# A change to a kernel

A Trainium2 kernel in Tile for eight cores. Each change is traced through the code before it is run; then its result is given, and at the end why.

## The inputs

From the reference program:

~~~python
kernel_name = 'mk_macaron_d1_jaxref_r8_90b18b'
~~~

The reference program's inputs, by name, type and shape, before any split over the cores:

~~~text
L0_attn_x: bfloat16 [4, 1024, 128]
L0_attn_w_qkv: bfloat16 [384, 128]
L0_attn_w_proj: bfloat16 [128, 128]
L0_attn_b_proj: bfloat16 [128]
L0_attn_rel_bias_table: bfloat16 [32, 16]
L0_ffn_ln1_w: bfloat16 [128]
L0_ffn_ln1_b: bfloat16 [128]
L0_ffn_w_qkv: bfloat16 [128, 384]
L0_ffn_w_proj: bfloat16 [128, 128]
L0_ffn_ln2_w: bfloat16 [128]
L0_ffn_ln2_b: bfloat16 [128]
L0_ffn_gate_w: bfloat16 [128, 8]
L0_ffn_gate_b: bfloat16 [8]
L0_ffn_w1: bfloat16 [8, 128, 512]
L0_ffn_w2: bfloat16 [8, 512, 128]
~~~

## The kernel

This version passes the check below.

~~~python
import heapq
from contextlib import ExitStack
import ml_dtypes
import numpy as np
import concourse.bass as bass
import concourse.tile as tile
from concourse import mybir
F32 = mybir.dt.float32
F16 = mybir.dt.float16
BF = mybir.dt.bfloat16
I32 = mybir.dt.int32
U32 = mybir.dt.uint32
ALU = mybir.AluOpType
ACTF = mybir.ActivationFunctionType
AX = mybir.AxisListType
EPS = 1e-5
GELU_K = 0.7978845608028654
SCALE = 8.0 ** -0.5
SHIFT_FFN = 45.0
L_MIN, L_MAX = 1e-26, 1e28
GROUPS = [list(range(8))]
BOUNDS = [0, 1, 2, 3, 4, 5, 6, 7, 8, 12, 16, 23, 32, 46, 64, 91]
def input_shard_spec():
    return {}
def _tables():
    onehots = []
    for o in range(3):
        rel = 383 - 128 * o - np.arange(512)
        a = np.abs(rel)
        buck = np.zeros(512, np.int64)
        for k, lo in enumerate(BOUNDS):
            buck[a >= lo] = k
        buck = buck + np.where(rel > 0, 16, 0)
        onehots.append((buck[None, :] == np.arange(32)[:, None]).astype(np.float32))
    onehot = np.stack(onehots, 1)
    sgn = np.zeros((8, 5), np.float32)
    for c in range(8):
        w0 = min(max(c - 1, 0), 5)
        for i in range(5):
            sgn[c, i] = 1.0 if (w0 + 3 + i) % 8 > c else 0.0
    masks = np.repeat(np.arange(128)[:, None] // 8 == np.arange(16)[None, :], 128, axis=1).astype(np.float16)
    iota8 = np.tile(np.arange(8, dtype=np.float32)[None, :], (128, 1))
    rel = np.arange(2048) - 1023
    buck = np.zeros(2048, np.int64)
    for k, lo in enumerate(BOUNDS):
        buck[np.abs(rel) >= lo] = k
    buck = buck + np.where(rel > 0, 16, 0)
    wide = (buck[None, :] == np.arange(32)[:, None]).astype(np.float32)
    return wide, onehot.astype(ml_dtypes.bfloat16), sgn, masks, iota8
class Engine:
    def __init__(self, engine, now, fixed, per_elem):
        self.engine, self.now, self.fixed, self.per_elem, self.free = engine, now, fixed, per_elem, 0.0
    def __getattr__(self, name):
        op = getattr(self.engine, name)
        def call(dst, *args, **kw):
            n = 1
            for d in dst.shape[1:]:
                n *= d
            self.free = max(self.free, self.now[0]) + self.fixed + n * self.per_elem
            return op(dst, *args, **kw)
        return call
    def done(self, latency=0.2):
        return max(self.free - self.now[0], 0.0) + latency
def kernel(tc, ins, outs):
    nc = tc.nc
    now = [0.0]
    S, G, SY = nc.scalar, nc.gpsimd, nc.sync
    V = Engine(nc.vector, now, 0.14, 0.00052)
    T = Engine(nc.tensor, now, 0.02, 0.00051)
    act = Engine(nc.scalar, now, 0.051, 0.000834)
    out = outs[0]
    x_d = ins["L0_attn_x"]
    wide_np, onehot_np, sgn_np, masks_np, iota_np = _tables()
    pid = nc.partition_id()
    off = (pid + 6) // 7 + pid // 7
    w0 = pid - off
    es = ExitStack()
    with es:
        cp = es.enter_context(tc.sbuf_pool(name="const", bufs=1))
        wk = es.enter_context(tc.sbuf_pool(name="work", bufs=3))
        ps = es.enter_context(tc.psum_pool(name="ps", bufs=1))
        dr = es.enter_context(tc.tile_pool(name="dram", bufs=1, space=bass.MemoryType.DRAM))
        main_pool = tc.sbuf_pool(name="main", bufs=1)
        mp = main_pool.__enter__()
        def st(n):
            return ps.tile([128, n, 512], F32, name=f"st{n}", tag=f"st{n}", bufs=3 - n)
        queue, rank = [], [0]
        held = []
        def misc(shape=(128, 512), dt=F32):
            mine = rank[0]
            queue.append(mine)
            while min(queue) < mine or (len(held) > 2 and (held[-3] is None or held[-3] > now[0])):
                yield 0.1
            queue.remove(mine)
            held.append(None)
            return ps.tile(list(shape), dt, name="misc", tag="misc", bufs=3), len(held) - 1
        def release(n, engine=None):
            held[n] = max((engine or V).free, now[0]) + 0.1
        xr = x_d[:, :, :].flatten_outer_dims().rearrange("(b n p) d -> p b n d", p=128, n=8)
        xown = cp.tile([128, 4, 128], BF, name="xown")
        SY.dma_start(out=xown[:, 0:1, :], in_=xr[:, 0:1, bass.ds(pid, 1), :].squeeze(2))
        id16 = cp.tile([128, 128], F16, name="id16")
        S.dma_start(out=id16[:], in_=nc.inline_tensor(np.eye(128, dtype=np.float16), name="identc")[:, :])
        SY.dma_start(out=xown[:, 1:4, :], in_=xr[:, 1:4, bass.ds(pid, 1), :].squeeze(2))
        wqkv = cp.tile([128, 384], BF, name="wqkv")
        S.dma_start(out=wqkv[:], in_=ins["L0_ffn_w_qkv"][:, :])
        idbf = cp.tile([128, 128], BF, name="idbf")
        fl16 = cp.tile([128, 128], F16, name="fl16")
        zeros = cp.tile([128, 144], BF, name="zeros")
        V.memset(zeros[:], 0.0)
        mhalf = cp.tile([128, 8], F32, name="mhalf")
        V.memset(mhalf[:], -0.5)
        warm = cp.tile([128, 8], F32, name="warm")
        S.activation(warm[:], mhalf[:], ACTF.Exp)
        def col(name):
            tb = cp.tile([128, 1], BF, name=name + "_b")
            S.dma_start(out=tb[:], in_=ins[name][:].rearrange("(p o) -> p o", o=1))
            tf = cp.tile([128, 1], F32, name=name + "_f")
            S.copy(tf[:], tb[:])
            return tf
        ln1w, ln1b = col("L0_ffn_ln1_w"), col("L0_ffn_ln1_b")
        masks = cp.tile([128, 16, 128], F16, name="masks")
        S.dma_start(out=masks[:], in_=nc.inline_tensor(masks_np, name="masksc")[:, :].rearrange("p (h q) -> p h q", h=16))
        vaug, kT = {}, {}
        for b in range(4):
            vaug["f", b] = mp.tile([128, 8, 16, 9], F16, name=f"vaf{b}")
            vaug["m", b] = mp.tile([128, 8, 16, 9], BF, name=f"vam{b}")
            for k in "fm":
                kT[k, b] = mp.tile([128, 1024], F16, name=f"kT{k}{b}")
            V.memset(vaug["f", b][:, :, :, 8:9], 1.0)
            V.memset(vaug["m", b][:, 0:3, :, 8:9], 1.0)
        qz = [mp.tile([128, 16, 128], F16, name=f"qz{b}") for b in range(4)]
        lall = cp.tile([128, 12, 16], F32, name="lall")
        W = {}
        after = []
        def late(**kw):
            d = SY.dma_start(**kw)
            tc.add_manual_dep(d.ins, after[3].ins.name, mybir.DependencyInfo(mybir.DependencyClass.Sync, mybir.DependencyReason.DATA))
        def row(name, n=128):
            tb = cp.tile([128, n], BF, name=name + "_r")
            late(out=tb[:], in_=ins[name][:].partition_broadcast(128))
            return tb
        def load_weights():
            W["proj"] = cp.tile([128, 128], BF, name="wproj")
            late(out=W["proj"][:], in_=ins["L0_ffn_w_proj"][:, :])
            W["w2row"], W["b2row"] = row("L0_ffn_ln2_w"), row("L0_ffn_ln2_b")
            W["gw"] = cp.tile([128, 8], BF, name="gw")
            late(out=W["gw"][:], in_=ins["L0_ffn_gate_w"][:, :])
            W["gb"] = row("L0_ffn_gate_b", 8)
            W["iota8"] = cp.tile([128, 8], F32, name="iota8")
            late(out=W["iota8"][:], in_=nc.inline_tensor(iota_np, name="iotac")[:, :])
            W["w1"] = cp.tile([128, 8, 512], BF, name="w1")
            late(out=W["w1"][:], in_=ins["L0_ffn_w1"][:, :, :].rearrange("e d h -> d e h"))
            W["w2"] = cp.tile([128, 4, 8, 128], BF, name="w2")
            for c in range(4):
                late(out=W["w2"][:, c], in_=ins["L0_ffn_w2"][:, c * 128:(c + 1) * 128, :].rearrange("e p d -> p e d"))
        def load_tables():
            W["tb"] = tb = cp.tile([32, 16], BF, name="tb")
            late(out=tb[:], in_=ins["L0_attn_rel_bias_table"][:, :])
            ohf = cp.tile([32, 512], BF, name="ohf")
            late(out=ohf[:], in_=nc.inline_tensor(onehot_np, name="onehotc")[:, bass.ds(off, 1), :].squeeze(1))
            wa = cp.tile([128, 3, 128], BF, name="wa")
            late(out=wa[:], in_=ins["L0_attn_w_qkv"][:, :].rearrange("(n p) d -> p n d", p=128))
            wpa = cp.tile([128, 128], BF, name="wpa")
            late(out=wpa[:], in_=ins["L0_attn_w_proj"][:, :])
            W["bp"] = row("L0_attn_b_proj")
            tfar = cp.tile([128, 2, 16], BF, name="tfar")
            late(out=tfar[:, 0, :], in_=ins["L0_attn_rel_bias_table"][15, :].partition_broadcast(128))
            late(out=tfar[:, 1, :], in_=ins["L0_attn_rel_bias_table"][31, :].partition_broadcast(128))
            sg = cp.tile([128, 5], F32, name="sg")
            late(out=sg[:], in_=nc.inline_tensor(sgn_np, name="sgnc")[bass.ds(pid, 1), :].squeeze(0).partition_broadcast(128))
            late(out=fl16[:], in_=nc.inline_tensor(np.eye(128, dtype=np.float16)[:, ::-1].copy(), name="flipc")[:, :])
            G.tensor_copy(idbf[:], id16[:])
            yield 18.0
            line = cp.tile([16, 512], BF, name="line")
            p, hn = yield from misc()
            T.matmul(p[0:16, :], tb[:], ohf[:], start=True, stop=True)
            yield T.done()
            act.activation(line[:], p[0:16, :], ACTF.Exp)
            release(hn, act)
            lined = dr.tile([16, 512], BF, name="lined")
            SY.dma_start(out=lined[:], in_=line[:])
            W["ebt"] = mp.tile([128, 16, 384], BF, name="ebt")
            lbase = lined[:]
            SY.dma_start(out=W["ebt"][:], in_=bass.AP(lbase.tensor, lbase.offset, [(1, 128), (512, 16), (1, 384)]))
            yield 1.0
            efar = cp.tile([128, 2, 16], F32, name="efar")
            act.activation(efar[:], tfar[:], ACTF.Exp)
            nsg = cp.tile([128, 5], F32, name="nsg")
            V.tensor_scalar(nsg[:], sg[:], -1.0, 1.0, ALU.mult, ALU.add)
            W["farf"] = farf = cp.tile([128, 5, 16], F32, name="farf")
            for n in range(5):
                V.tensor_scalar(farf[:, n, :], efar[:, 0, :], nsg[:, n:n + 1], None, ALU.mult)
                V.scalar_tensor_tensor(farf[:, n, :], efar[:, 1, :], sg[:, n:n + 1], farf[:, n, :], ALU.mult, ALU.add)
            for b in range(4):
                V.tensor_copy(vaug["m", b][:, 3:8, :, 8:9], farf[:].unsqueeze(3))
            yield 1.0
            W["waT"] = cp.tile([128, 3, 128], BF, name="waT")
            p, hn = yield from misc((128, 1024), BF)
            for i in range(3):
                T.transpose(p[:, i * 128:(i + 1) * 128], wa[:, i, :], idbf[:])
            T.transpose(p[:, 384:512], wpa[:], idbf[:])
            yield T.done()
            V.tensor_copy(W["waT"][:], p[:, 0:384].rearrange("p (n d) -> p n d", n=3))
            W["wpaT"] = cp.tile([128, 128], BF, name="wpaT")
            V.tensor_copy(W["wpaT"][:], p[:, 384:512])
            release(hn)
        def rpow(w, n):
            r = wk.tile([128, n], F32, name="rs_d", tag=f"rs_d{n}")
            G.tensor_tensor(r[:], w, mhalf[:, 0:n], ALU.pow)
            return r
        def stats(src, n):
            st6 = wk.tile([128, n, 6], F32, name="st6", tag=f"st6_{n}")
            mv = wk.tile([128, n, 2], F32, name="mv", tag=f"mv_{n}")
            for i in range(n):
                V.bn_stats(st6[:, i, :], src[:, i, :])
            for i in range(n):
                V.bn_aggr(mv[:, i, :], st6[:, i, :])
            return mv
        def double_rs(mv, n):
            w = wk.tile([128, 2 * n], F32, name="rs_w", tag=f"rs_w{n}")
            V.tensor_scalar(w[:, 0:n], mv[:, :, 1], EPS, None, ALU.add)
            V.tensor_scalar(w[:, n:2 * n], mv[:, :, 1], 1.0 + EPS, EPS * EPS, ALU.mult, ALU.add)
            return rpow(w[:], 2 * n)
        def norm1(dst, src, m, rs):
            V.tensor_scalar(dst, src, m, rs, ALU.subtract, ALU.mult)
        def tp(dst, src, w=None, b=None):
            p, hn = yield from misc((128, 1024), F16)
            T.transpose(p[:, 0:128], src, id16[:])
            yield T.done()
            if w is None:
                after.append(V.tensor_copy(dst, p[:, 0:128]))
            else:
                after.append(V.tensor_scalar(dst, p[:, 0:128], w[:], b[:], ALU.mult, ALU.add))
            release(hn)
        def q_proj(b, wq, xT):
            p, hn = yield from misc()
            T.matmul(p[:, 0:128], wq, xT, start=True, stop=True)
            yield T.done()
            q16 = wk.tile([128, 1, 128], F16, name="q16")
            V.tensor_copy(q16[:, 0, :], p[:, 0:128])
            release(hn)
            for i in range(2):
                V.tensor_tensor(qz[b][:, 8 * i:8 * i + 8, :], q16[:].to_broadcast([128, 8, 128]), masks[:, 8 * i:8 * i + 8, :], ALU.mult)
        def kv(b, kind, wk_, wv, blocks, far=None, fast=False):
            va = vaug[kind, b]
            for i in range(2):
                p, hn = yield from misc()
                for n in range(4):
                    T.matmul(p[:, n * 128:(n + 1) * 128], wk_, blocks[4 * i + n], start=True, stop=True)
                yield T.done()
                (act.copy if fast else V.tensor_copy)(kT[kind, b][:, i * 512:(i + 1) * 512], p[:])
                release(hn, act if fast else V)
                p, hn = yield from misc()
                for n in range(4):
                    T.matmul(p[:, n * 128:(n + 1) * 128], blocks[4 * i + n], wv, start=True, stop=True)
                yield T.done()
                src = p[:].rearrange("p (n h d) -> p n h d", n=4, h=16)
                lo = 4 if far is None else (3 if i == 0 else 0)
                if lo:
                    V.tensor_copy(va[:, 4 * i:4 * i + lo, :, 0:8], src[:, 0:lo])
                if lo < 4:
                    f0 = 4 * i + lo - 3
                    V.tensor_tensor(va[:, 4 * i + lo:4 * i + 4, :, 0:8], src[:, lo:4],
                                    far[:, f0:f0 + 4 - lo, :].unsqueeze(3).to_broadcast([128, 4 - lo, 16, 8]), ALU.mult)
                release(hn)
                yield V.done()
        def project(o, w, resid, dst):
            oT = wk.tile([128, 128], F16, name="oT")
            yield from tp(oT[:], o[:])
            yield V.done()
            p, hn = yield from misc()
            T.matmul(p[:, 0:128], oT[:], w, start=True, stop=True)
            yield T.done()
            V.tensor_tensor(dst, p[:, 0:128], resid, ALU.add)
            release(hn)
        def moe(z, xcur, xnew):
            mv = stats(z[:].unsqueeze(1), 1)
            ve = wk.tile([128, 1], F32, name="rs_ve")
            V.tensor_scalar(ve[:], mv[:, :, 1], EPS, None, ALU.add)
            rs = rpow(ve[:], 1)
            x2 = wk.tile([128, 128], F32, name="x2a")
            V.scalar_tensor_tensor(x2[:], z[:], mv[:, 0, 0:1], W["w2row"][:], ALU.subtract, ALU.mult)
            G.tensor_scalar(xnew[:], z[:], 0.5, 1.0, ALU.mult, ALU.mult)
            G.tensor_tensor(xnew[:], xnew[:], xcur, ALU.add)
            yield V.done(0.5)
            xh = wk.tile([128, 128], F16, name="xh2")
            V.scalar_tensor_tensor(xh[:], x2[:], rs[:], W["b2row"][:], ALU.mult, ALU.add)
            yield V.done()
            x2T = wk.tile([128, 128], F16, name="x2T")
            yield from tp(x2T[:], xh[:])
            yield V.done()
            p, hn = yield from misc()
            T.matmul(p[:, 0:8], x2T[:], W["gw"][:], start=True, stop=True)
            yield T.done()
            lg = wk.tile([128, 8], F32, name="lg")
            V.tensor_tensor(lg[:], p[:, 0:8], W["gb"][:], ALU.add)
            release(hn)
            oh = wk.tile([128, 8], F32, name="oh")
            ohq = wk.tile([128, 8], F32, name="ohq")
            m8 = wk.tile([128, 8], F32, name="m8")
            i8 = wk.tile([128, 8], U32, name="i8")
            f8 = wk.tile([128, 1], F32, name="f8")
            V.max(m8[:], lg[:])
            V.max_index(i8[:], m8[:], lg[:])
            V.tensor_copy(f8[:], i8[:, 0:1])
            V.tensor_scalar(oh[:], W["iota8"][:], f8[:], None, ALU.is_equal)
            V.tensor_scalar(ohq[:], oh[:], 0.25, None, ALU.mult)
            xk = wk.tile([128, 8, 128], F16, name="xk")
            for e in range(8):
                if e < 3:
                    G.tensor_scalar(xk[:, e, :], xh[:], oh[:, e:e + 1], 1.0, ALU.mult, ALU.mult)
                else:
                    V.tensor_scalar(xk[:, e, :], xh[:], oh[:, e:e + 1], None, ALU.mult)
            yield V.done(0.5)
            xm = wk.tile([128, 8, 128], F16, name="xm")
            p, hn = yield from misc((128, 8, 128), F16)
            for e in range(8):
                T.transpose(p[:, e, :], xk[:, e, :], id16[:])
            yield T.done()
            V.tensor_copy(xm[:], p[:])
            release(hn)
            yield V.done()
            p, hn = yield from misc((128, 4, 128))
            for hc in range(4):
                for e in range(8):
                    T.matmul(p[:, hc, :], W["w1"][:, e, hc * 128:(hc + 1) * 128], xm[:, e, :], start=e == 0, stop=e == 7)
                yield 0.5 if hc < 3 else T.done()
            odd = wk.tile([128, 128], F32, name="odd")
            h = wk.tile([128, 4, 128], F16, name="h")
            xs = wk.tile([128, 4, 128], F16, name="xs")
            u = wk.tile([128, 4, 128], F16, name="u")
            V.tensor_copy(xs[:], p[:, 0:4, :])
            release(hn)
            V.tensor_tensor(u[:], xs[:], xs[:], ALU.mult)
            V.tensor_scalar(u[:], u[:], 0.044715 * GELU_K, GELU_K, ALU.mult, ALU.add)
            V.tensor_tensor(u[:], u[:], xs[:], ALU.mult)
            yield V.done()
            act.activation(u[:], u[:], ACTF.Tanh)
            yield act.done()
            V.tensor_scalar(u[:], u[:], 1.0, None, ALU.add)
            V.tensor_tensor(h[:], u[:], xs[:], ALU.mult)
            yield V.done()
            for i in range(2):
                p, hn = yield from misc()
                for hc in range(4):
                    T.matmul(p[:], h[:, hc, :], W["w2"][:, hc, 4 * i:4 * i + 4, :].rearrange("p e d -> p (e d)"), start=hc == 0, stop=hc == 3)
                    if hc == 1:
                        yield 0.5
                yield T.done()
                for k in range(4):
                    e = 4 * i + k
                    if e == 1:
                        V.tensor_scalar(odd[:], p[:, 128:256], ohq[:, 1:2], None, ALU.mult)
                    else:
                        a = odd if k % 2 else xnew
                        V.scalar_tensor_tensor(a[:], p[:, k * 128:(k + 1) * 128], ohq[:, e:e + 1], a[:], ALU.mult, ALU.add)
                release(hn)
            V.tensor_tensor(xnew[:], xnew[:], odd[:], ALU.add)
            yield V.done(0.3)
        def gather(key, src, dt, width=128):
            dst = mp.tile([128, 8, width], dt, name=f"ag_{key}")
            with tc.collective(replica_groups=GROUPS, shared_outs=[dst[:]], sems=1) as cc:
                (recv,) = cc.sems
                inc = cc.remote_dma_broadcast_einops(dst[:], src, remote_sem=recv, repeat="R p f -> S p R f")
                cc.wait_inc(recv, inc, acquire=[dst[:]])
            return dst
        res, x1, x2 = {}, {}, {}
        def ffn_in(b, xn, key, fast=False):
            mv = stats(xn.unsqueeze(1), 1)
            r = double_rs(mv, 1)
            yield V.done(1.1)
            xh = wk.tile([128, 128], F16, name="xho")
            norm1(xh[:], xn, mv[:, 0, 0:1], r[:, 1:2])
            yield V.done()
            xT = cp.tile([128, 128], F16, name=f"xT{key}")
            yield from tp(xT[:], xh[:], ln1w, ln1b)
            ag = gather(key, xT[:], F16)
            yield V.done()
            yield from q_proj(b, wqkv[:, 0:128], xT[:])
            y = cp.tile([128, 128], F32, name=f"y{key}")
            nm = wk.tile([128, 1], F32, name="nm")
            G.tensor_scalar(nm[:], mv[:, 0, 0:1], r[:, 0:1], -1.0, ALU.mult, ALU.mult)
            G.tensor_scalar(y[:], xn, r[:, 0:1], nm[:], ALU.mult, ALU.add)
            res[key] = y
            yield 3.0
            yield from kv(b, "f", wqkv[:, 128:256], wqkv[:, 256:384], [ag[:, n, :] for n in range(8)], fast=fast)
        def front(b):
            yield from ffn_in(b, xown[:, b, :], f"a{b}", fast=b == 0)
            ready.add((0, b))
        def post1(b, o):
            z = wk.tile([128, 128], F32, name="z")
            yield from project(o, W["proj"][:], res[f"a{b}"][:], z[:])
            x1[b] = xn = cp.tile([128, 128], F32, name=f"x1_{b}")
            yield from moe(z, xown[:, b, :], xn)
            mv = stats(xn[:].unsqueeze(1), 1)
            ve = wk.tile([128, 1], F32, name="rs_ve")
            V.tensor_scalar(ve[:], mv[:, :, 1], EPS, None, ALU.add)
            rs = rpow(ve[:], 1)
            yield V.done(1.0)
            xh = wk.tile([128, 128], F16, name="xho")
            norm1(xh[:], xn[:], mv[:, 0, 0:1], rs[:])
            G.tensor_tensor(xn[:], xn[:], W["bp"][:], ALU.add)
            yield V.done()
            xT = cp.tile([128, 2, 128], F16, name=f"xTm{b}")
            p, hn = yield from misc((128, 8, 128), F16)
            T.transpose(p[:, 0, :], xh[:], fl16[:])
            T.transpose(p[:, 1, :], xh[:], id16[:])
            yield T.done()
            V.tensor_copy(xT[:], p[:, 0:2, :])
            release(hn)
            ag = gather(f"m{b}", xT[:, 0, :], F16)
            yield V.done()
            yield from q_proj(b, W["waT"][:, 0, :], xT[:, 1, :])
            yield 2.0
            flat = ag[:].rearrange("p r f -> p (r f)")
            blocks = []
            for n in range(8):
                blk = (w0 + (10 - n if n < 3 else 8 + n)) % 8
                blocks.append(flat[:, bass.ds(blk * 128, 128)])
            yield from kv(b, "m", W["waT"][:, 1, :], W["waT"][:, 2, :], blocks, W["farf"])
            ready.add((1, b))
        def post2(b, o):
            x2[b] = xn = cp.tile([128, 128], F32, name=f"x2_{b}")
            yield from project(o, W["wpaT"][:], x1[b][:], xn[:])
            yield from ffn_in(b, xn[:], f"c{b}")
            ready.add((2, b))
        def post3(b, o):
            z = wk.tile([128, 128], F32, name="z")
            yield from project(o, W["proj"][:], res[f"c{b}"][:], z[:])
            xn = wk.tile([128, 128], F32, name="x3")
            yield from moe(z, x2[b][:], xn)
            xb = wk.tile([128, 128], BF, name="xfin")
            V.tensor_copy(xb[:], xn[:])
            ag = gather(f"o{b}", xb[:], BF)
            SY.dma_start(out=out[b, :, :].rearrange("(c p) d -> p c d", p=128), in_=ag[:])
            yield 0
        flag = cp.tile([1, 1], I32, name="flag")
        def range_check():
            flat = lall[:].rearrange("p i h -> p (i h)")
            good = wk.tile([128, 192], F32, name="good")
            V.tensor_scalar(good[:], flat, L_MIN, None, ALU.is_ge)
            V.scalar_tensor_tensor(good[:], flat, L_MAX, good[:], ALU.is_le, ALU.mult)
            cnt = cp.tile([128, 16], F32, name="cnt")
            V.memset(cnt[:], 0.0)
            V.tensor_reduce(cnt[:, 0:1], good[:], AX.X, ALU.add)
            yield V.done()
            ag = gather("cnt", cnt[:], F32, 16)
            yield 4.0
            tot = wk.tile([128, 1], F32, name="tot")
            V.tensor_reduce(tot[:], ag[:].rearrange("p r f -> p (r f)"), AX.X, ALU.add)
            ones = wk.tile([128, 1], F32, name="ones")
            V.memset(ones[:], 1.0)
            yield V.done()
            p, hn = yield from misc()
            T.matmul(p[0:1, 0:1], tot[:], ones[:], start=True, stop=True)
            yield T.done()
            V.tensor_scalar(flag[:], p[0:1, 0:1], 128.0 * 8 * 192 - 0.5, None, ALU.is_lt)
            release(hn)
        def run(gen):
            for dt in gen:
                now[0] += dt
        def exact(ep):
            id32 = ep.tile([128, 128], F32, name="id32")
            V.tensor_copy(id32[:], id16[:])
            fl32 = ep.tile([128, 128], F32, name="fl32")
            V.tensor_copy(fl32[:], fl16[:])
            wp32 = {}
            for kind, w in (("f", W["proj"]), ("m", W["wpaT"])):
                wp32[kind] = ep.tile([128, 128], F32, name=f"wp32{kind}")
                V.tensor_copy(wp32[kind][:], w[:])
            tb32 = ep.tile([32, 16], F32, name="tb32")
            V.tensor_copy(tb32[:], W["tb"][:])
            wide = ep.tile([32, 2048], F32, name="wide")
            SY.dma_start(out=wide[:], in_=nc.inline_tensor(wide_np, name="widec")[:, :])
            line = ep.tile([16, 2048], F32, name="linex")
            for i in range(4):
                p, hn = yield from misc()
                T.matmul(p[0:16, :], tb32[:], wide[:, i * 512:(i + 1) * 512], start=True, stop=True)
                V.tensor_copy(line[:, i * 512:(i + 1) * 512], p[0:16, :])
                release(hn)
            lined = dr.tile([16, 2048], F32, name="linexd")
            SY.dma_start(out=lined[:], in_=line[:])
            rows = dr.tile([16, 128, 1920], F32, name="rowsd")
            lb = lined[:]
            SY.dma_start(out=rows[:], in_=bass.AP(lb.tensor, lb.offset, [(2048, 16), (1, 128), (1, 1920)]))
            xs = ep.tile([128, 8, 128], F32, name="ex_x")
            ys = ep.tile([128, 8, 128], F32, name="ex_y")
            xb = ep.tile([128, 8, 128], BF, name="ex_b")
            xT = ep.tile([128, 1024], F16, name="ex_xT")
            xTq = ep.tile([128, 1024], F16, name="ex_xTq")
            k32 = ep.tile([128, 1024], F32, name="ex_k")
            q32 = ep.tile([128, 1024], F32, name="ex_q")
            v32 = ep.tile([128, 8, 128], F32, name="ex_v")
            qm = ep.tile([128, 128], F32, name="ex_qm")
            sb = ep.tile([128, 1024], F32, name="ex_s")
            bias = ep.tile([128, 1024], F32, name="ex_bias")
            pT = ep.tile([128, 8, 128], F32, name="ex_pT")
            oall = ep.tile([128, 128], F32, name="ex_o")
            oT = ep.tile([128, 128], F32, name="ex_oT")
            small = ep.tile([128, 4], F32, name="ex_small")
            zt = ep.tile([128, 128], F32, name="ex_z")
            xc = ep.tile([128, 128], F32, name="ex_xc")
            xn = ep.tile([128, 128], F32, name="ex_xn")
            xh = ep.tile([128, 128], F16, name="ex_xh")
            def norm(dst, src):
                mv = stats(src, 1)
                ve = wk.tile([128, 1], F32, name="rs_ve")
                V.tensor_scalar(ve[:], mv[:, :, 1], EPS, None, ALU.add)
                r = rpow(ve[:], 1)
                norm1(dst, src.squeeze(1), mv[:, 0, 0:1], r[:])
            def layer(kind):
                wq, wk_, wv = [wqkv[:, i * 128:(i + 1) * 128] if kind == "f" else W["waT"][:, i, :] for i in range(3)]
                with tc.For_i(0, 8, 1) as n:
                    V.tensor_copy(xc[:], xs[:, bass.ds(n, 1), :].squeeze(1))
                    if kind == "f":
                        norm(zt[:], xc[:].unsqueeze(1))
                        V.tensor_copy(ys[:, bass.ds(n, 1), :].squeeze(1), zt[:])
                        norm(xh[:], zt[:].unsqueeze(1))
                    else:
                        norm(xh[:], xc[:].unsqueeze(1))
                    for dst, idn in ((xT, id16), (xTq, id16 if kind == "f" else fl16)):
                        p, hn = yield from misc((128, 1024), F16)
                        T.transpose(p[:, 0:128], xh[:], idn[:])
                        if kind == "f":
                            V.tensor_scalar(dst[:, bass.ds(n * 128, 128)], p[:, 0:128], ln1w[:], ln1b[:], ALU.mult, ALU.add)
                        else:
                            V.tensor_copy(dst[:, bass.ds(n * 128, 128)], p[:, 0:128])
                        release(hn)
                for i in range(2):
                    cols = slice(i * 512, (i + 1) * 512)
                    for dst, w, src in ((k32, wk_, xT), (q32, wq, xTq)):
                        p, hn = yield from misc()
                        T.matmul(p[:], w, src[:, cols], start=True, stop=True)
                        V.tensor_copy(dst[:, cols], p[:])
                        release(hn)
                    p, hn = yield from misc()
                    for n in range(4):
                        T.matmul(p[:, n * 128:(n + 1) * 128], xT[:, (4 * i + n) * 128:(4 * i + n + 1) * 128], wv, start=True, stop=True)
                    V.tensor_copy(v32[:, 4 * i:4 * i + 4, :].rearrange("p n d -> p (n d)"), p[:])
                    release(hn)
                with tc.For_i(0, 8, 1) as n:
                    with tc.For_i(0, 16, 1) as h:
                        V.tensor_tensor(qm[:], q32[:, bass.ds(n * 128, 128)], masks[:, bass.ds(h, 1), :].squeeze(1), ALU.mult)
                        if kind == "m":
                            SY.dma_start(out=bias[:], in_=rows[bass.ds(h, 1), :, bass.ds(896 - n * 128, 1024)].squeeze(0))
                        for i in range(2):
                            cols = slice(i * 512, (i + 1) * 512)
                            p, hn = yield from misc()
                            T.matmul(p[:], qm[:], k32[:, cols], start=True, stop=True)
                            if kind == "m":
                                V.scalar_tensor_tensor(sb[:, cols], p[:], SCALE, bias[:, cols], ALU.mult, ALU.add)
                            else:
                                V.tensor_scalar(sb[:, cols], p[:], SCALE, None, ALU.mult)
                            release(hn)
                        V.tensor_reduce(small[:, 0:1], sb[:], AX.X, ALU.max)
                        V.tensor_scalar(sb[:], sb[:], small[:, 0:1], None, ALU.subtract)
                        S.activation(sb[:], sb[:], ACTF.Exp)
                        V.tensor_reduce(small[:, 1:2], sb[:], AX.X, ALU.add)
                        V.reciprocal(small[:, 2:3], small[:, 1:2])
                        for i in range(2):
                            p, hn = yield from misc()
                            for c in range(4):
                                T.transpose(p[:, c * 128:(c + 1) * 128], sb[:, (4 * i + c) * 128:(4 * i + c + 1) * 128], id32[:])
                            V.tensor_copy(pT[:, 4 * i:4 * i + 4, :].rearrange("p n d -> p (n d)"), p[:])
                            release(hn)
                        p, hn = yield from misc()
                        for c in range(8):
                            T.matmul(p[:, 0:8], pT[:, c, :], v32[:, c, bass.ds(h * 8, 8)], start=c == 0, stop=c == 7)
                        V.tensor_scalar(oall[:, bass.ds(h * 8, 8)], p[:, 0:8], small[:, 2:3], None, ALU.mult)
                        release(hn)
                    p, hn = yield from misc()
                    T.transpose(p[:, 0:128], oall[:], (id32 if kind == "f" else fl32)[:])
                    V.tensor_copy(oT[:], p[:, 0:128])
                    release(hn)
                    V.tensor_copy(xc[:], xs[:, bass.ds(n, 1), :].squeeze(1))
                    p, hn = yield from misc()
                    T.matmul(p[:, 0:128], oT[:], wp32[kind][:], start=True, stop=True)
                    if kind == "f":
                        V.tensor_tensor(zt[:], p[:, 0:128], ys[:, bass.ds(n, 1), :].squeeze(1), ALU.add)
                        release(hn)
                        yield from moe(zt, xc[:], xn)
                    else:
                        V.tensor_tensor(xn[:], p[:, 0:128], xc[:], ALU.add)
                        release(hn)
                        V.tensor_tensor(xn[:], xn[:], W["bp"][:], ALU.add)
                    V.tensor_copy(xs[:, bass.ds(n, 1), :].squeeze(1), xn[:])
            with tc.For_i(0, 4, 1) as b:
                SY.dma_start(out=xb[:], in_=xr[:, bass.ds(b, 1), :, :].squeeze(1))
                V.tensor_copy(xs[:], xb[:])
                for kind in "fmf":
                    yield from layer(kind)
                V.tensor_copy(xb[:], xs[:])
                SY.dma_start(out=out[bass.ds(b, 1), :, :].squeeze(0).rearrange("(n p) d -> p n d", p=128), in_=xb[:])
        ready = set()
        heap, count = [], [0]
        def spawn(t, gen, order):
            count[0] += 1
            heapq.heappush(heap, (t, order, count[0], gen))
        acc_free = [0.0]
        posts = [post1, post2, post3]
        def finish(layer, b, acc):
            rl = wk.tile([128, 16, 1], F32, name="rl")
            V.reciprocal(rl[:], acc[:, :, 8:9])
            o = wk.tile([128, 128], F16, name="o")
            V.tensor_tensor(o[:].rearrange("p (h d) -> p h d", h=16), acc[:, :, 0:8], rl[:].to_broadcast([128, 16, 8]), ALU.mult)
            V.tensor_copy(lall[:, layer * 4 + b, :], acc[:, :, 8])
            acc_free[0] = V.free + 0.1
            yield V.done()
            if (layer, b) == (2, 3):
                spawn(now[0] + 2.0, range_check(), 20)
            yield from posts[layer](b, o)
        def attentions():
            todo, phase = [], 0
            for layer in range(3):
                for b in range(4):
                    units = [(j, kc) for kc in range(8) for j in range(4)]
                    first = True
                    while units:
                        slot = 1 if phase % 3 else 2
                        n = min(slot, len(units))
                        phase += 1
                        todo.append((layer, b, units[:n], slot, first, n == len(units)))
                        units, first = units[n:], False
            filled, waiting, accs = [], [], {}
            def fill():
                rnd = todo.pop(0)
                layer, b, units, slot, _, _ = rnd
                kt, qt = kT["m" if layer == 1 else "f", b], qz[b]
                p = st(slot)
                for u, (j, kc) in enumerate(units):
                    T.matmul(p[:, u, :], kt[:, kc * 128:(kc + 1) * 128],
                             qt[:, 4 * j:4 * j + 4, :].rearrange("p h q -> p (h q)"), start=True, stop=True)
                filled.append((rnd, p, T.free))
            def pv(rnd, pt):
                layer, b, units, _, first, last = rnd
                va = vaug["m" if layer == 1 else "f", b]
                if first:
                    accs[b] = acc = ps.tile([128, 16, 9], F32, name="acc", tag="acc", bufs=1)
                    T.matmul(acc[:].rearrange("p h d -> p (h d)"), zeros[:, 0:128], zeros[:, 0:144], start=True, stop=True, skip_group_check=True)
                acc = accs[b]
                for u, (j, kc) in enumerate(units):
                    for k in range(4):
                        T.matmul(acc[:, 4 * j + k, :], pt[:, u, k, :], va[:, kc, 4 * j + k, :],
                                 start=False, stop=True, skip_group_check=True)
                if last:
                    acc_free[0] = None
                    spawn(now[0] + T.done(), finish(layer, b, acc), layer * 4 + b)
            def drain(keep):
                while len(waiting) > keep:
                    if waiting[0][0][4] and (acc_free[0] is None or acc_free[0] > now[0]):
                        break
                    pv(*waiting.pop(0))
            while todo or filled:
                while todo and len(filled) < 3 and todo[0][0:2] in ready:
                    fill()
                if not filled:
                    drain(0)
                    yield 0.3
                    continue
                rnd, p, free = filled.pop(0)
                layer, b, units, _, _, _ = rnd
                n = len(units)
                if free + 0.2 > now[0]:
                    yield free + 0.2 - now[0]
                pt = wk.tile([128, 2, 4, 128], BF, name="pt", bufs=12)
                act.activation(pt[:, 0:n].rearrange("p u h q -> p u (h q)"), p[:, 0:n], ACTF.Exp,
                               bias=0.0 if layer == 1 else -SHIFT_FFN, scale=SCALE)
                yield act.done(0.0)
                if todo and todo[0][0:2] in ready:
                    fill()
                near = [u for u, (j, kc) in enumerate(units) if layer == 1 and kc < 3]
                for u in near:
                    j, kc = units[u]
                    V.tensor_tensor(pt[:, u], pt[:, u], W["ebt"][:, 4 * j:4 * j + 4, 128 * kc:128 * kc + 128], ALU.mult)
                waiting.append((rnd, pt))
                drain(3 if layer == 1 else 0)
            while waiting:
                drain(0)
                yield 0.3
        def weights():
            while len(after) < 4:
                yield 0.5
            load_weights()
            yield 1.0
            yield from load_tables()
        ordered = tc.manual_schedule(engines={mybir.EngineType.PE, mybir.EngineType.Activation, mybir.EngineType.DVE})
        ordered.__enter__()
        spawn(3.6, front(0), -4)
        spawn(3.7, attentions(), -5)
        spawn(18.0, weights(), 1)
        for b in range(1, 4):
            spawn(6.0 + 3.0 * b, front(b), b - 4)
        while heap:
            t, order, _, gen = heapq.heappop(heap)
            now[0], rank[0] = t, order
            try:
                dt = next(gen)
            except StopIteration:
                continue
            spawn(t + dt, gen, order)
        ordered.__exit__(None, None, None)
        main_pool.__exit__(None, None, None)
        bad = nc.values_load(flag[0:1, 0:1], min_val=0, max_val=1)
        with tc.If(bad > 0):
            with tc.sbuf_pool(name="exact", bufs=1) as ep:
                run(exact(ep))
~~~

## The check

Each version is built for the chip and then run in the instruction-level simulator with its race detector on. The run must end, and the outputs must be finite and agree with the reference within bounds. A version can fail by a data race, a semaphore race, a deadlock, NaN or inf, wrong values, a read of memory that it has not written, or a refusal by the build. The simulator fills memory that was never written with NaN and refuses most reads of bytes that still belong to an earlier tile. Tile gives a tile its slot at its first write; tiles of one tag take their slots in the order in which the code first writes them, while other ready work may be reordered; a deadlock over slots is found when the kernel is built. The race detector takes semaphore waits and drains, with what follows from them, as order. Queue order serves between TensorE's matmuls and transposes, except in the row-tile case below; on another engine it does not order a compute instruction's write after an earlier compute instruction's read, whatever the distance. It also counts as data races, when nothing orders them, two engines on one PSUM bank and 32-partition quadrant, reads included; two matmuls from different row tiles of one tiling mode into one bank and quadrant; and two Pool instructions in which different Q7 cores both read or both write the same 16 partitions, the cores being counted from each operand's start partition. A wait on an engine's compute instruction covers its earlier compute instructions. Most reads of SBUF or PSUM bytes last written under another tensor's name are refused, padding included.

## Change 1, to the kernel above

~~~diff
--- before.py
+++ after.py
@@ -17,6 +17,7 @@
 GELU_K = 0.7978845608028654
 SCALE = 8.0 ** -0.5
 SHIFT_FFN = 45.0
+GATHER = 3.3
 L_MIN, L_MAX = 1e-26, 1e28
 GROUPS = [list(range(8))]
 BOUNDS = [0, 1, 2, 3, 4, 5, 6, 7, 8, 12, 16, 23, 32, 46, 64, 91]
@@ -121,14 +122,11 @@
         ln1w, ln1b = col("L0_ffn_ln1_w"), col("L0_ffn_ln1_b")
         masks = cp.tile([128, 16, 128], F16, name="masks")
         S.dma_start(out=masks[:], in_=nc.inline_tensor(masks_np, name="masksc")[:, :].rearrange("p (h q) -> p h q", h=16))
-        vaug, kT = {}, {}
+        send, kT, vaug = {}, {}, {}
         for b in range(4):
-            vaug["f", b] = mp.tile([128, 8, 16, 9], F16, name=f"vaf{b}")
-            vaug["m", b] = mp.tile([128, 8, 16, 9], BF, name=f"vam{b}")
-            for k in "fm":
-                kT[k, b] = mp.tile([128, 1024], F16, name=f"kT{k}{b}")
-            V.memset(vaug["f", b][:, :, :, 8:9], 1.0)
-            V.memset(vaug["m", b][:, 0:3, :, 8:9], 1.0)
+            for k in "amc":
+                send[k, b] = cp.tile([128, 272], F16, name=f"send{k}{b}")
+                V.memset(send[k, b][:, 128:272].rearrange("p (h d) -> p h d", h=16)[:, :, 8:9], 1.0)
         qz = [mp.tile([128, 16, 128], F16, name=f"qz{b}") for b in range(4)]
         lall = cp.tile([128, 12, 16], F32, name="lall")
         W = {}
@@ -192,8 +190,6 @@
             for n in range(5):
                 V.tensor_scalar(farf[:, n, :], efar[:, 0, :], nsg[:, n:n + 1], None, ALU.mult)
                 V.scalar_tensor_tensor(farf[:, n, :], efar[:, 1, :], sg[:, n:n + 1], farf[:, n, :], ALU.mult, ALU.add)
-            for b in range(4):
-                V.tensor_copy(vaug["m", b][:, 3:8, :, 8:9], farf[:].unsqueeze(3))
             yield 1.0
             W["waT"] = cp.tile([128, 3, 128], BF, name="waT")
             p, hn = yield from misc((128, 1024), BF)
@@ -233,38 +229,22 @@
             else:
                 after.append(V.tensor_scalar(dst, p[:, 0:128], w[:], b[:], ALU.mult, ALU.add))
             release(hn)
-        def q_proj(b, wq, xT):
+        def qkv(b, key, wq, wk_, wv, xq, xkv):
+            snd = send[key, b]
             p, hn = yield from misc()
-            T.matmul(p[:, 0:128], wq, xT, start=True, stop=True)
-            yield T.done()
+            T.matmul(p[:, 0:128], wk_, xkv, start=True, stop=True)
+            T.matmul(p[:, 128:256], xkv, wv, start=True, stop=True)
+            T.matmul(p[:, 256:384], wq, xq, start=True, stop=True)
+            yield T.done()
+            V.tensor_copy(snd[:, 0:128], p[:, 0:128])
+            V.tensor_copy(snd[:, 128:272].rearrange("p (h d) -> p h d", h=16)[:, :, 0:8], p[:, 128:256].rearrange("p (h d) -> p h d", h=16))
+            ag = gather(f"{key}{b}", snd[:], F16, 272)
             q16 = wk.tile([128, 1, 128], F16, name="q16")
-            V.tensor_copy(q16[:, 0, :], p[:, 0:128])
+            V.tensor_copy(q16[:, 0, :], p[:, 256:384])
             release(hn)
             for i in range(2):
                 V.tensor_tensor(qz[b][:, 8 * i:8 * i + 8, :], q16[:].to_broadcast([128, 8, 128]), masks[:, 8 * i:8 * i + 8, :], ALU.mult)
-        def kv(b, kind, wk_, wv, blocks, far=None, fast=False):
-            va = vaug[kind, b]
-            for i in range(2):
-                p, hn = yield from misc()
-                for n in range(4):
-                    T.matmul(p[:, n * 128:(n + 1) * 128], wk_, blocks[4 * i + n], start=True, stop=True)
-                yield T.done()
-                (act.copy if fast else V.tensor_copy)(kT[kind, b][:, i * 512:(i + 1) * 512], p[:])
-                release(hn, act if fast else V)
-                p, hn = yield from misc()
-                for n in range(4):
-                    T.matmul(p[:, n * 128:(n + 1) * 128], blocks[4 * i + n], wv, start=True, stop=True)
-                yield T.done()
-                src = p[:].rearrange("p (n h d) -> p n h d", n=4, h=16)
-                lo = 4 if far is None else (3 if i == 0 else 0)
-                if lo:
-                    V.tensor_copy(va[:, 4 * i:4 * i + lo, :, 0:8], src[:, 0:lo])
-                if lo < 4:
-                    f0 = 4 * i + lo - 3
-                    V.tensor_tensor(va[:, 4 * i + lo:4 * i + 4, :, 0:8], src[:, lo:4],
-                                    far[:, f0:f0 + 4 - lo, :].unsqueeze(3).to_broadcast([128, 4 - lo, 16, 8]), ALU.mult)
-                release(hn)
-                yield V.done()
+            return ag
         def project(o, w, resid, dst):
             oT = wk.tile([128, 128], F16, name="oT")
             yield from tp(oT[:], o[:])
@@ -366,31 +346,31 @@
                 cc.wait_inc(recv, inc, acquire=[dst[:]])
             return dst
         res, x1, x2 = {}, {}, {}
-        def ffn_in(b, xn, key, fast=False):
+        def ffn_in(b, xn, key):
             mv = stats(xn.unsqueeze(1), 1)
             r = double_rs(mv, 1)
             yield V.done(1.1)
             xh = wk.tile([128, 128], F16, name="xho")
             norm1(xh[:], xn, mv[:, 0, 0:1], r[:, 1:2])
             yield V.done()
-            xT = cp.tile([128, 128], F16, name=f"xT{key}")
+            xT = wk.tile([128, 128], F16, name="xT")
             yield from tp(xT[:], xh[:], ln1w, ln1b)
-            ag = gather(key, xT[:], F16)
-            yield V.done()
-            yield from q_proj(b, wqkv[:, 0:128], xT[:])
-            y = cp.tile([128, 128], F32, name=f"y{key}")
+            yield V.done()
+            ag = yield from qkv(b, key, wqkv[:, 0:128], wqkv[:, 128:256], wqkv[:, 256:384], xT[:], xT[:])
+            y = cp.tile([128, 128], F32, name=f"y{key}{b}")
             nm = wk.tile([128, 1], F32, name="nm")
             G.tensor_scalar(nm[:], mv[:, 0, 0:1], r[:, 0:1], -1.0, ALU.mult, ALU.mult)
             G.tensor_scalar(y[:], xn, r[:, 0:1], nm[:], ALU.mult, ALU.add)
-            res[key] = y
-            yield 3.0
-            yield from kv(b, "f", wqkv[:, 128:256], wqkv[:, 256:384], [ag[:, n, :] for n in range(8)], fast=fast)
+            res[key, b] = y
+            kT["f", b] = ag[:, :, 0:128]
+            vaug["f", b] = ag[:, :, 128:272].rearrange("p r (h d) -> p r h d", h=16)
+            yield GATHER
         def front(b):
-            yield from ffn_in(b, xown[:, b, :], f"a{b}", fast=b == 0)
+            yield from ffn_in(b, xown[:, b, :], "a")
             ready.add((0, b))
         def post1(b, o):
             z = wk.tile([128, 128], F32, name="z")
-            yield from project(o, W["proj"][:], res[f"a{b}"][:], z[:])
+            yield from project(o, W["proj"][:], res["a", b][:], z[:])
             x1[b] = xn = cp.tile([128, 128], F32, name=f"x1_{b}")
             yield from moe(z, xown[:, b, :], xn)
             mv = stats(xn[:].unsqueeze(1), 1)
@@ -402,32 +382,40 @@
             norm1(xh[:], xn[:], mv[:, 0, 0:1], rs[:])
             G.tensor_tensor(xn[:], xn[:], W["bp"][:], ALU.add)
             yield V.done()
-            xT = cp.tile([128, 2, 128], F16, name=f"xTm{b}")
+            xT = wk.tile([128, 2, 128], F16, name="xTm")
             p, hn = yield from misc((128, 8, 128), F16)
             T.transpose(p[:, 0, :], xh[:], fl16[:])
             T.transpose(p[:, 1, :], xh[:], id16[:])
             yield T.done()
             V.tensor_copy(xT[:], p[:, 0:2, :])
             release(hn)
-            ag = gather(f"m{b}", xT[:, 0, :], F16)
-            yield V.done()
-            yield from q_proj(b, W["waT"][:, 0, :], xT[:, 1, :])
-            yield 2.0
+            yield V.done()
+            ag = yield from qkv(b, "m", W["waT"][:, 0, :], W["waT"][:, 1, :], W["waT"][:, 2, :], xT[:, 1, :], xT[:, 0, :])
+            yield GATHER
+            kT["m", b] = mp.tile([128, 8, 128], F16, name=f"kTm{b}")
+            vaug["m", b] = mp.tile([128, 8, 16, 9], BF, name=f"vam{b}")
             flat = ag[:].rearrange("p r f -> p (r f)")
-            blocks = []
             for n in range(8):
-                blk = (w0 + (10 - n if n < 3 else 8 + n)) % 8
-                blocks.append(flat[:, bass.ds(blk * 128, 128)])
-            yield from kv(b, "m", W["waT"][:, 1, :], W["waT"][:, 2, :], blocks, W["farf"])
+                base = ((w0 + (8 + n)) % 8) * 272
+                V.tensor_copy(kT["m", b][:, n, :], flat[:, bass.ds(base, 128)])
+                vals = flat[:, bass.ds(base + 128, 144)]
+                if n < 3:
+                    V.tensor_copy(vaug["m", b][:, n].rearrange("p h d -> p (h d)"), vals)
+                else:
+                    V.tensor_tensor(vaug["m", b][:, n], vals.rearrange("p (h d) -> p h d", h=16),
+                                    W["farf"][:, n - 3, :].unsqueeze(2).to_broadcast([128, 16, 9]), ALU.mult)
+                if n == 3:
+                    yield V.done(0.0)
+            yield V.done()
             ready.add((1, b))
         def post2(b, o):
             x2[b] = xn = cp.tile([128, 128], F32, name=f"x2_{b}")
             yield from project(o, W["wpaT"][:], x1[b][:], xn[:])
-            yield from ffn_in(b, xn[:], f"c{b}")
+            yield from ffn_in(b, xn[:], "c")
             ready.add((2, b))
         def post3(b, o):
             z = wk.tile([128, 128], F32, name="z")
-            yield from project(o, W["proj"][:], res[f"c{b}"][:], z[:])
+            yield from project(o, W["proj"][:], res["c", b][:], z[:])
             xn = wk.tile([128, 128], F32, name="x3")
             yield from moe(z, x2[b][:], xn)
             xb = wk.tile([128, 128], BF, name="xfin")
@@ -629,7 +617,7 @@
                 kt, qt = kT["m" if layer == 1 else "f", b], qz[b]
                 p = st(slot)
                 for u, (j, kc) in enumerate(units):
-                    T.matmul(p[:, u, :], kt[:, kc * 128:(kc + 1) * 128],
+                    T.matmul(p[:, u, :], kt[:, kc, :],
                              qt[:, 4 * j:4 * j + 4, :].rearrange("p h q -> p (h q)"), start=True, stop=True)
                 filled.append((rnd, p, T.free))
             def pv(rnd, pt):
@@ -663,7 +651,7 @@
                 n = len(units)
                 if free + 0.2 > now[0]:
                     yield free + 0.2 - now[0]
-                pt = wk.tile([128, 2, 4, 128], BF, name="pt", bufs=12)
+                pt = wk.tile([128, 2, 4, 128], BF, name="pt", bufs=9)
                 act.activation(pt[:, 0:n].rearrange("p u h q -> p u (h q)"), p[:, 0:n], ACTF.Exp,
                                bias=0.0 if layer == 1 else -SHIFT_FFN, scale=SCALE)
                 yield act.done(0.0)
@@ -672,7 +660,7 @@
                 near = [u for u, (j, kc) in enumerate(units) if layer == 1 and kc < 3]
                 for u in near:
                     j, kc = units[u]
-                    V.tensor_tensor(pt[:, u], pt[:, u], W["ebt"][:, 4 * j:4 * j + 4, 128 * kc:128 * kc + 128], ALU.mult)
+                    V.tensor_tensor(pt[:, u], pt[:, u], W["ebt"][:, 4 * j:4 * j + 4, 128 * (2 - kc):128 * (3 - kc)], ALU.mult)
                 waiting.append((rnd, pt))
                 drain(3 if layer == 1 else 0)
             while waiting:
~~~

### Trace

1. Hunks in diff order.
 - `GATHER = 3.3` is a modelled delay.
 - `vaf`, `vam`, `kT` and their memsets go; twelve `send{k}{b}` tiles [128,272] F16 arrive with column 8 of each head set to 1.0.
 - The `farf` copies into `vaug["m"]` go.
 - `q_proj` and `kv` become `qkv`: three matmuls into one `misc` bank, two copies to `send`, then a gather of width 272.
 - `ffn_in` moves `xT` to `wk` and makes `kT["f",b]`, `vaug["f",b]` views of the gathered tile.
 - `post1` moves `xTm` to `wk` and unpacks the gather into new `kTm`, `vam`.
 - `fill` indexes `kt[:, kc, :]`; `pt` goes from 12 slots to 9; the `ebt` index is mirrored.

2. Is every byte of `send` written before it is broadcast? Columns 0:128 come from `V.tensor_copy(snd[:, 0:128], p[:, 0:128])`. Columns 128:272 are 16 heads of 9: elements 0:8 come from the second copy, element 8 from the startup memset. The names `send{k}{b}` are written once per layer and batch, so no later write meets a DMA still reading.

3. Three `start=True` matmuls share one `misc` bank at columns 0:128, 128:256, 256:384. The Trainium skill's PSUM page says that `first_mm` clears bits over the bank and not data; each group is a single matmul, so nothing is lost. The evacuations are all on VectorE and come before `release(hn)`. Columns 384:512 are not read.

4. The operands. K is `wk_`.T @ `xkv`, [feature, token]; V is `xkv`.T @ `wv`, [token, feature]; q uses `xq`. For layer 1, `xq` is `xT[:, 1, :]` (id16) and `xkv` is `xT[:, 0, :]` (fl16), as in the removed calls. `ag` is [128,8,272], so `ag[:, :, 0:128]` gives `kt[:, kc, :]` [128,128], and `va[:, kc, 4*j+k, :]` gives nine contiguous F16 values. `pt` stays BF against F16 for layers 0 and 2, the former dtype pair.

5. Is the near window still aligned? Formerly kc=0 was block w0+2 with `ebt` columns 0:128, and kc=2 was block w0 with 256:384. Now kc=0 is block w0 with `128*(2-0)` = 256:384, kc=1 is 128:256, kc=2 is w0+2 with 0:128. The pairs are the same. For n=3..7 the block remains w0+8+n mod 8 and the factor `farf[:, n-3]` is unchanged. The denominator column is now 1.0 × farf, the value formerly copied; for n<3 it is 1.0 through the plain copy.

6. Bounds of the dynamic reads: `base` is at most 7×272 = 1904; 1904+128+144 = 2176 = 8×272, the row's end. All offsets are even F16 elements, hence legally aligned for VectorE. `tensor_tensor` takes two SBUF inputs both starting at partition 0. The `vam` output is BF in SBUF. Tile follows the gather's write through `acquire=[dst[:]]`.

7. Does replacing `kT["f",b]` disturb an earlier layer? `ffn_in` with key "c" is reached only from `post2(b)`, which `finish(1,b)` starts after the last layer-1 product of b. Layer-0 matmuls of b were already emitted; they use their own tile `ag_a{b}`, not `ag_c{b}`. `qz[b]` is rewritten at the same points as before.

8. `xT` and `xTm` now rotate over three slots. A fourth `xT` written on VectorE ahead of the first one's `qkv` matmuls could stop the ordered queues. Fronts start at 3.6, 9, 12 and 15, and `misc` serves the lowest rank first, so an older front is not passed; posts are an attention batch apart. Four at once look unlikely.

9. Space, in bytes per partition, since the total is close.
 - `const` without `send`: about 37,376 (`w1` and `w2` 16,384, `masks` 4,096, `y` 4,096, `x1`/`x2` 4,096, the rest small). `send`: 12×544 = 6,528. Sum 43,904.
 - `work`: `pt` 9×2,048 = 18,432; other tags about 14,112 × 3 = 42,336. Sum 60,768.
 - `main`: `qz` 16,384; twelve gathers 12×4,352 = 52,224; `ag_o` 8,192; `ag_cnt` 512; `kTm` 8,192; `vam` 9,216; `ebt` 12,288. Sum 107,008.
 - Total 211,680, against about 208 KiB. It fits by some 1.1 KiB. With 10 `pt` slots it would be 213,728 and would not, which explains the 9. The `exact` pool, about 62 KB, opens after `main` closes.

10. Can nine `pt` slots deadlock? `drain` breaks while `acc_free` is None or later than `now`, so `waiting` may grow. If nine rounds wait and a tenth `act.activation(pt...)` is emitted, ScalarE waits on a slot that a later `pv` frees, and PE, in manual order, can be held by fills that need that same ScalarE progress.

11. Count for it. Rounds hold 2, 1, 1 units, about 0.91, 0.47 and 0.47 µs, so 0.62 µs on average. In layers 0 and 2 `keep` is 0, so nine waiting rounds need about 5.6 µs of block. In layer 1 three already wait, so six more need about 3.7 µs. The block lasts `T.done()` (about 0.3), the VectorE backlog, and `finish` (three operations, about 0.6). A backlog near 2.8 µs is therefore needed in layer 1. A near multiply costs 0.41 µs against 0.47 µs of exponent, so VectorE is busy at exactly that boundary.

12. What else adds backlog there? `qkv` queues about 1.4 µs of mask products. The unpack queues 8×0.42 = 3.4 µs but is cut by `if n == 3: yield V.done(0.0)`. Generators yield on `V.done()`, and by then most other `post1` work is at its end, with `post2` lighter. Reaching ten rounds needs several chunks stacked at one moment; the printed lines do not fix that moment without running the whole model.

13. Removed names: no remaining line uses `q_proj`, `kv` or `fast`; `res` is keyed by tuple in all users. `after` still receives four entries from the fronts' `tp`, so `after[3]` exists. `exact` uses none of the removed tiles.

14. Weighing: data, layout and order close. The riskiest new access is the dynamic unpack of the 272-wide gather, closed by 1904+272 = 2176 and by the acquire on `dst`. What stays open is a slot deadlock on `pt` at a layer-1 boundary and, less, the 1.1 KiB space margin. The forecast is a pass, with deadlock the likeliest failure.

Verdict before the run: it passes the check (chance of passing: 70 in 100).

### Result

The version deadlocked.

~~~text
concourse.bass_interp.DeadlockException: Deadlock detected!
Tile pt_1842 (needed by I-1843, InstActivation from kernel.py::61) is waiting for a slot of tag 'pt' (without tag= or offset=, a tile's tag is its name) of pool 'work' (bufs=9); all of that tag's slots are held by pt_1757, pt_1774, pt_1787, pt_1805, pt_1812, pt_1817, pt_1822, pt_1830, pt_1837.
Tile st2_1849 (needed by I-1850, InstMatmult from kernel.py::61) is waiting for a slot of tag 'st2' (without tag= or offset=, a tile's tag is its name) of pool 'ps' (bufs=1); all of that tag's slots are held by st2_1825.
If the tiles on a line above must be live at the same time, raise bufs= for their tag or give some of them another tag.
Core 0, ins I-1851, InstMatmult from kernel.py::61 deadlocked waiting for instruction I-1850, InstMatmult from kernel.py::61 to start in instruction I-1851
Core 0, ins I-1853, InstMatmult from kernel.py::61 deadlocked waiting for instruction I-1851, InstMatmult from kernel.py::61 to start in instruction I-1853
Core 0, ins I-1857, InstMatmult from kernel.py::61 deadlocked waiting for instruction I-1854, InstMatmult from concourse/kernels/
~~~

## Trying a fix

Steps 10 to 12 found this: `pt_1842`, needed by ScalarE's `I-1843`, is the tenth round, with `pt_1757` to `pt_1837` in the nine slots; `st2_1849` blocks PE's `I-1850` behind `st2_1825`. A repair must emit the oldest `pv` before a tenth `pt` is written.

~~~diff
--- before.py
+++ after.py
@@ -652,4 +652,8 @@
                 if free + 0.2 > now[0]:
                     yield free + 0.2 - now[0]
+                drain(8)
+                while len(waiting) > 8:
+                    yield 0.1
+                    drain(8)
                 pt = wk.tile([128, 2, 4, 128], BF, name="pt", bufs=9)
                 act.activation(pt[:, 0:n].rearrange("p u h q -> p u (h q)"), p[:, 0:n], ACTF.Exp,
~~~

At most eight rounds wait when a `pt` is written, so the ninth slot's `pv` is already emitted. PE work ahead of it needs only earlier activations, because a fill runs at most three rounds ahead. `finish` runs from the heap and sets `acc_free`, so the wait ends. No space is added. Left over are the `xT` rotation, the narrow space margin and values that the deadlock hid. Chance of passing: 84 in 100.

The patched version passed the check.

The run confirms that holding the pile at eight before each exponent ends the deadlock and that it hid no second fault that the check can see; the patched version was not run on a chip. It cures the fault and gives up only exponents ahead of a held `pv`. "A repair must emit the oldest `pv` before a tenth `pt` is written" is too strong: before the fill at `I-1850` suffices. Step 12 did not find the fault but set it aside.

## Why change 1 failed

What decides the case is that a slot-freeing read has to be emitted ahead of any instruction on the same ordered queue that depends on the waiting write. The rule comes from the code's `manual_schedule` for PE, ScalarE and VectorE, and from the check's slots at first write. Before the change no line capped `waiting` either: the tag had three more slots. How high the pile rose then is not printed, only that it passed.

On a chip. The build stops while the instructions are being ordered, so no program exists and nothing reaches a chip.

The trace in hindsight. Step 10 wrote out this very cycle; step 12 set it aside with "the printed lines do not fix that moment without running the whole model". The clock is ordinary printed Python with fixed constants, so the moment can be computed. Above all, no printed line kept `waiting` below nine, and step 14 passed it without a closing line. The patched version adds that line.

Step 11 also left its load count unfinished. In layer 1 units 0 to 11 have kc below 3, exactly the first nine rounds. They put 12 × 0.41 = 4.9 µs on VectorE during about 5.6 µs of exponent, before any other work.

Step 12's "`post2` lighter" is true beside `post1`, but it was no reason to set the load aside: `post2` calls `ffn_in`, which calls `qkv` with its own two mask products, about 1.3 µs. That most other `post1` work is by then at its end was unchecked: `post1` of batch 3 starts only after layer 0's last product, as layer 1 begins.

That the failing batch lay in layer 1 is likely, not printed.

To carry over. When a change cuts `bufs` of a tag whose tiles pile up behind a condition, find the line that caps the pile below the new count. If none exists and a manually ordered engine emits later fills before the freeing reads, compute the pile from the printed clock or expect a slot deadlock.
